# A change to a kernel

A Trainium2 kernel in Tile. Each change is traced through the code before it is run; then its result is given, and at the end why.

## The reference

~~~python
import numpy as np
import jax
import jax.numpy as jnp
def _softmax(x, axis=-1):
    return jax.nn.softmax(x, axis=axis)
def _gelu(x):
    return jax.nn.gelu(x, approximate=True)
def _silu(x):
    return jax.nn.silu(x)
def _sigmoid(x):
    return jax.nn.sigmoid(x)
def _layernorm(x, axis=-1, eps=1e-05):
    m = jnp.mean(x, axis=axis, keepdims=True)
    v = jnp.var(x, axis=axis, keepdims=True)
    return (x - m) / jnp.sqrt(v + eps)
def _scatter_add(tgt, idx, src, axis=0):
    return tgt.at[idx].add(src)
def _segment_sum(src, seg, n):
    return jax.ops.segment_sum(src, seg, n)
kernel_name = 'mk_gnn_preln_d1_gnn_r16_5f8bbf'
def setup_inputs(seed: int=0):
    np.random.seed(seed)
    _w = jnp.asarray
    def _rec_inputs():
        import jax
        import jax.numpy as jnp
        _gk = jax.random.key(seed)
        x = -0.0006008 + 1.001 * jax.random.normal(jax.random.fold_in(_gk, 1), (6250, 256), jnp.float32)
        src = jax.random.randint(jax.random.fold_in(_gk, 2), (100000,), 0, 6250, jnp.int32)
        dst = jnp.minimum((6250 * jax.random.uniform(jax.random.fold_in(_gk, 3), (100000,)) ** 2.0).astype(jnp.int32), 99999)
        _o = jnp.argsort(dst, stable=True)
        src = src[_o]
        dst = dst[_o]
        return (x, src, dst)
    x, src, dst = _rec_inputs()
    def _L0_gnn_setup():
        import jax, jax.numpy as jnp
        import numpy as np
        N_NODES = 625
        N_EDGES = 20000
        IN_F, HID_F, OUT_F = (256, 512, 256)
        def _glorot(key, shape):
            lim = np.sqrt(6.0 / (shape[0] + shape[1]))
            return jax.random.uniform(key, shape, jnp.float32, -lim, lim)
        def _sage_mean(h, src, dst, n, deg, W_self, W_neigh, b):
            msum = jax.ops.segment_sum(h[src], dst, num_segments=n)
            h_neigh = msum / jnp.clip(deg, 1.0)[:, None]
            return h @ W_self + h_neigh @ W_neigh + b
        def _sage_pool(h, src, dst, n, deg, W_pool, b_pool, W_self, W_neigh, b):
            hp = jax.nn.relu(h @ W_pool + b_pool)
            hmax = jax.ops.segment_max(hp[src], dst, num_segments=n)
            hmax = jnp.where(deg[:, None] > 0, hmax, 0.0)
            return h @ W_self + hmax @ W_neigh + b
        def _sage_gcn(h, src, dst, n, deg, W_neigh, b):
            msum = jax.ops.segment_sum(h[src], dst, num_segments=n)
            h_neigh = (msum + h) / (deg + 1.0)[:, None]
            return h_neigh @ W_neigh + b
        key = jax.random.key(seed)
        ks = jax.random.split(key, 16)
        inp = {'features': jax.random.normal(ks[0], (N_NODES, IN_F), jnp.float32), 'edge_src': jax.random.randint(ks[1], (N_EDGES,), 0, N_NODES, jnp.int32), 'edge_dst': jax.random.randint(ks[2], (N_EDGES,), 0, N_NODES, jnp.int32), 'W1_self': _glorot(ks[3], (IN_F, HID_F)), 'W1_neigh': _glorot(ks[4], (IN_F, HID_F)), 'b1': jnp.zeros((HID_F,), jnp.float32), 'W2_pool': _glorot(ks[5], (HID_F, HID_F)), 'b2_pool': jnp.zeros((HID_F,), jnp.float32), 'W2_self': _glorot(ks[6], (HID_F, HID_F)), 'W2_neigh': _glorot(ks[7], (HID_F, HID_F)), 'b2': jnp.zeros((HID_F,), jnp.float32), 'W3_neigh': _glorot(ks[8], (HID_F, HID_F)), 'b3': jnp.zeros((HID_F,), jnp.float32), 'W4_self': _glorot(ks[9], (HID_F, HID_F)), 'W4_neigh': _glorot(ks[10], (HID_F, HID_F)), 'b4': jnp.zeros((HID_F,), jnp.float32), 'W_fc': _glorot(ks[11], (HID_F, OUT_F)), 'b_fc': jnp.zeros((OUT_F,), jnp.float32)}
        return inp
    _L0_gnn_all = _L0_gnn_setup()
    _L0_gnn_in = {k: v for k, v in _L0_gnn_all.items() if k in ('W1_self', 'W1_neigh', 'b1', 'W2_pool', 'b2_pool', 'W2_self', 'W2_neigh', 'b2', 'W3_neigh', 'b3', 'W4_self', 'W4_neigh', 'b4', 'W_fc', 'b_fc')}
    del _L0_gnn_all
    return {'x': x, 'src': src, 'dst': dst, 'L0_gnn_W1_self': _L0_gnn_in['W1_self'], 'L0_gnn_W1_neigh': _L0_gnn_in['W1_neigh'], 'L0_gnn_b1': _L0_gnn_in['b1'], 'L0_gnn_W2_pool': _L0_gnn_in['W2_pool'], 'L0_gnn_b2_pool': _L0_gnn_in['b2_pool'], 'L0_gnn_W2_self': _L0_gnn_in['W2_self'], 'L0_gnn_W2_neigh': _L0_gnn_in['W2_neigh'], 'L0_gnn_b2': _L0_gnn_in['b2'], 'L0_gnn_W3_neigh': _L0_gnn_in['W3_neigh'], 'L0_gnn_b3': _L0_gnn_in['b3'], 'L0_gnn_W4_self': _L0_gnn_in['W4_self'], 'L0_gnn_W4_neigh': _L0_gnn_in['W4_neigh'], 'L0_gnn_b4': _L0_gnn_in['b4'], 'L0_gnn_W_fc': _L0_gnn_in['W_fc'], 'L0_gnn_b_fc': _L0_gnn_in['b_fc']}
def reference(x, src, dst, L0_gnn_W1_self, L0_gnn_W1_neigh, L0_gnn_b1, L0_gnn_W2_pool, L0_gnn_b2_pool, L0_gnn_W2_self, L0_gnn_W2_neigh, L0_gnn_b2, L0_gnn_W3_neigh, L0_gnn_b3, L0_gnn_W4_self, L0_gnn_W4_neigh, L0_gnn_b4, L0_gnn_W_fc, L0_gnn_b_fc):
    import jax
    import jax.numpy as jnp
    def _L0_gnn_ref(features, edge_src, edge_dst, W1_self, W1_neigh, b1, W2_pool, b2_pool, W2_self, W2_neigh, b2, W3_neigh, b3, W4_self, W4_neigh, b4, W_fc, b_fc):
        import jax, jax.numpy as jnp
        import numpy as np
        N_NODES = 625
        N_EDGES = 20000
        IN_F, HID_F, OUT_F = (256, 512, 256)
        def _glorot(key, shape):
            lim = np.sqrt(6.0 / (shape[0] + shape[1]))
            return jax.random.uniform(key, shape, jnp.float32, -lim, lim)
        def _sage_mean(h, src, dst, n, deg, W_self, W_neigh, b):
            msum = jax.ops.segment_sum(h[src], dst, num_segments=n)
            h_neigh = msum / jnp.clip(deg, 1.0)[:, None]
            return h @ W_self + h_neigh @ W_neigh + b
        def _sage_pool(h, src, dst, n, deg, W_pool, b_pool, W_self, W_neigh, b):
            hp = jax.nn.relu(h @ W_pool + b_pool)
            hmax = jax.ops.segment_max(hp[src], dst, num_segments=n)
            hmax = jnp.where(deg[:, None] > 0, hmax, 0.0)
            return h @ W_self + hmax @ W_neigh + b
        def _sage_gcn(h, src, dst, n, deg, W_neigh, b):
            msum = jax.ops.segment_sum(h[src], dst, num_segments=n)
            h_neigh = (msum + h) / (deg + 1.0)[:, None]
            return h_neigh @ W_neigh + b
        n = features.shape[0]
        deg = jax.ops.segment_sum(jnp.ones(edge_dst.shape[0], features.dtype), edge_dst, num_segments=n)
        h = _sage_mean(features, edge_src, edge_dst, n, deg, W1_self, W1_neigh, b1)
        h = _sage_pool(h, edge_src, edge_dst, n, deg, W2_pool, b2_pool, W2_self, W2_neigh, b2)
        h = _sage_gcn(h, edge_src, edge_dst, n, deg, W3_neigh, b3)
        h = _sage_mean(h, edge_src, edge_dst, n, deg, W4_self, W4_neigh, b4)
        return h @ W_fc + b_fc
    h = jnp.maximum(_layernorm(x, axis=-1), 0.0)
    x = x + _L0_gnn_ref(h, src, dst, L0_gnn_W1_self, L0_gnn_W1_neigh, L0_gnn_b1, L0_gnn_W2_pool, L0_gnn_b2_pool, L0_gnn_W2_self, L0_gnn_W2_neigh, L0_gnn_b2, L0_gnn_W3_neigh, L0_gnn_b3, L0_gnn_W4_self, L0_gnn_W4_neigh, L0_gnn_b4, L0_gnn_W_fc, L0_gnn_b_fc)
    return x
_drawn_inputs = setup_inputs
def setup_inputs(seed=0):
    import zlib
    import numpy as np
    out = dict(_drawn_inputs(seed))
    spreads = {'L0_gnn_b1': (0.0, 0.1),
     'L0_gnn_b2_pool': (0.0, 0.1),
     'L0_gnn_b2': (0.0, 0.1),
     'L0_gnn_b3': (0.0, 0.1),
     'L0_gnn_b4': (0.0, 0.1),
     'L0_gnn_b_fc': (0.0, 0.1)}
    factors = {}
    for name, (base, spread) in spreads.items():
        noise = np.random.default_rng([zlib.crc32(name.encode()), seed]).standard_normal(out[name].shape)
        drawn = base * np.exp(spread * noise) if base else spread * noise
        out[name] = jnp.asarray(drawn.astype(out[name].dtype))
    for name, factor in factors.items():
        out[name] = (out[name] * factor).astype(out[name].dtype)
    return out
~~~

## The kernel

This version passes the check below. Parts that the changes do not touch are left out, as marked.

~~~python
import math
from contextlib import ExitStack
import concourse.bass as bass
import concourse.tile as tile
from concourse import mybir
from concourse.masks import make_identity
from concourse._compat import with_exitstack
F32 = mybir.dt.float32
BF16 = mybir.dt.bfloat16
F16 = mybir.dt.float16
F8 = mybir.dt.float8e4
I32 = mybir.dt.int32
AF = mybir.ActivationFunctionType
ALU = mybir.AluOpType
AX = mybir.AxisListType
PSUM = bass.MemoryType.PSUM
DRAM = bass.MemoryType.DRAM
P = 128
EPS = 1e-5
PAD = 8191
G = 4
BLOCKS = (52, 100, 220, 180, 130, 100)
# ... lines 23 to 29 stand in the diff
EARLY_AT = 250
def _edges_below(n, E, N):
    f = math.sqrt(min(n, N) / N)
    return E * f, Z_SIGMA * math.sqrt(E * f * (1.0 - f))
def _edges_between(lo, hi, E, N):
    p = math.sqrt(min(hi, N) / N) - math.sqrt(lo / N)
    return E * p + Z_SIGMA * math.sqrt(E * p * (1.0 - p))
@with_exitstack
def kernel_body(ctx, tc, *aps):
    nc = tc.nc
    keep = ctx.enter_context(tc.tile_pool(name="keep", bufs=1))
    bad = keep.tile([P, 8], F32, name="bad")
    nc.vector.memset(bad, 0.0)
    flag = []
    def settle(fp, pp):
        worst = fp.tile([P, 1], F32, name="worst")
        nc.vector.tensor_reduce(worst, bad, AX.X, ALU.max)
        ones = fp.tile([P, P], F32, name="ones_f")
        nc.vector.memset(ones, 1.0)
        pw = pp.tile([P, 1], F32, name="pw_f")
        nc.tensor.matmul(pw, ones, worst, start=True, stop=True)
        odd = fp.tile([P, 1], F32, name="odd")
        nc.vector.tensor_scalar(odd, pw, 1.0, None, op0=ALU.min)
        oddI = fp.tile([P, 1], I32, name="oddI")
        nc.vector.tensor_copy(oddI, odd)
        flag.append(nc.values_load(oddI[:1, :1], min_val=0, max_val=1))
    fast_path(tc, bad, settle, *aps)
    general = flag[0]
    with tc.If(general > 0):
        general_path(tc, *aps)
@with_exitstack
def fast_path(
    ctx, tc, bad, settle, x, src, dst,
    W1_self, W1_neigh, b1, W2_pool, b2_pool, W2_self, W2_neigh, b2,
    W3_neigh, b3, W4_self, W4_neigh, b4, W_fc, b_fc, out,
):
    nc = tc.nc
    N, FI = x.shape
    E = src.shape[0]
    FH = W1_self.shape[1]
    FO = W_fc.shape[1]
    NT = (N + P - 1) // P
    NFULL = N // P
    NREM = N - NFULL * P
    NP = NT * P
    T = (E + P - 1) // P
    EP = T * P
    KI = FI // P
    KH = FH // P
    LG = 7
    assert NT % LG == 0 and FO == FI and 2 * FO == FH and E % 16 == 0 and sum(BLOCKS) == T
    JR = (T + P - 1) // P
    EX = JR * P * P
    NG = (T + G - 1) // G
    g_of = []
    for d in range(NT):
        m, s = _edges_below(d * P, E, N)
        m1, s1 = _edges_below((d + 1) * P, E, N)
        g0 = int(max(0.0, m - s) // (G * P)) if d else 0
        g1 = NG - 1 if d == NT - 1 else min(NG - 1, int((m1 + s1) // (G * P)))
        g_of.append((g0, g1))
    JC = g_of[HUB[0]][0] * G // P
    offs = [0]
    for tb in BLOCKS:
        offs.append(offs[-1] + tb * P)
    NB = len(BLOCKS)
    b_of = []
    for d in range(NT):
        m, s = _edges_below(d * P, E, N)
        m1, s1 = _edges_below((d + 1) * P, E, N)
        lo, hi = max(0.0, m - s) if d else 0.0, m1 + s1
        bl = [b for b in range(NB) if offs[b + 1] > lo and (offs[b] < hi or b == 0)]
        if d == NT - 1 and NB - 1 not in bl:
            bl.append(NB - 1)
        b_of.append((bl[0], bl[-1]))
    H1, H3, H4 = HUB
    WT = P // WIN
    NW = WT * H4
    assert H1 <= H3 <= H4 and NW + 1 <= 3 * P
    k_of = [math.ceil(_edges_between(w * WIN, (w + 1) * WIN, E, N) / P) for w in range(NW)]
# ... lines 110 to 796 left out
        d1, has = t(), t()
        nc.vector.tensor_scalar(d1, deg, 1.0, None, op0=ALU.add)
        nc.vector.reciprocal(rgcn, d1)
        nc.vector.tensor_scalar(has, deg, 0.0, None, op0=ALU.is_gt)
# ... lines 801 to 1066 left out
                        for _ in steps:
                            pass
                        top.close()
                        early_pool.append(
                            top.enter_context(tc.tile_pool(name="early3", bufs=1)))
                    if at <= EARLY_AT:
                        hub.advance(math.ceil(len(first) * max(0, at - 16) / (EARLY_AT - 16)))
                    else:
                        hub.advance(len(first) + math.ceil(
                            len(rest) * (at - EARLY_AT) / (T - 100 - EARLY_AT)))
                    early.advance(early.done + math.ceil(early.left() / 40))
                    if s0 + k > 2 and ends and next(ends[0], 0) == 0:
                        ends.pop(0)
                        tiles += [d for d in reversed(range(NT)) if b_of[d][0] == last_b]
                    if tiles and not ends and begun2 < NT * (at - FIRST_AT) / (T - 20 - FIRST_AT):
                        now.append(done2(tiles.pop(0)))
                        begun2 += 1
                    for g in list(now):
                        if next(g, 0) == 0:
                            now.remove(g)
                r0 = s0 // 2
                if s0 + n < tb:
                    t = t0 + s0 + 1
                    nc.vector.scalar_tensor_tensor(
                        X[:, 0, :], prev, same[:, t : t + 1], X[:, 0, :],
                        op0=ALU.mult, op1=ALU.max,
                    )
                    n = 1
                nc.sync.dma_start(
                    runs[b][r0 * P : (r0 + n) * P, :].rearrange("(g p) f -> p g f", p=P),
                    X[:, :n, :],
                )
            end = carry(b, prev)
            next(end)
            ends.append(end)
            last_b = b
        for _ in end:
            pass
        tiles += [d for d in reversed(range(NT)) if b_of[d][0] == 0]
        while tiles or now:
            if tiles and len(now) < 2:
                now.append(done2(tiles.pop(0)))
            for g in list(now):
                if next(g, 0) == 0:
                    now.remove(g)
        early.advance(len(early.work))
        nc.vector.tensor_scalar(most[:, : H1 * WT], most[:, : H1 * WT], less, None, op0=ALU.add)
        nc.vector.tensor_reduce(bad[:, 3:4], most, AX.X, ALU.max)
        nc.vector.tensor_scalar(bad[:, 3:4], bad[:, 3:4], 0.0, None, op0=ALU.is_gt)
    def stream(pool, chunks):
        got, wide = {}, {}
        where = {(d, s): i for i, (d, s0, s1) in enumerate(chunks) for s in range(s0, s1)}
        def load(i):
            if i >= len(chunks):
                return
            d, s0, s1 = chunks[i]
            got[i] = pool.tile([P, 7, P], F8, name="ac", bufs=5)
            t = got[i][:, : s1 - s0, :]
            nc.scalar.dma_start(t.bitcast(BF16), tab_a[d, :, s0:s1, :])
        def widen(i):
            if i < len(chunks):
                n = chunks[i][2] - chunks[i][1]
                wide[i] = pool.tile([P, 7, P], F32, name="af", bufs=3)
                nc.scalar.copy(wide[i][:, :n, :], got.pop(i)[:, :n, :])
        for i in range(4):
            load(i)
        widen(0)
        def block(d, s):
            i = where[d, s]
            if s == chunks[i][1]:
                load(i + 4)
                widen(i + 1)
            return wide[i][:, s - chunks[i][1], :]
        return block
    def resident(pool, table, F, s0, s1):
        zt = pool.tile([P, s1 - s0, F], F32, name=f"zt{s0}", bufs=1)
        nc.sync.dma_start(zt, table[s0 * P : s1 * P, :].rearrange("(c p) f -> p c f", p=P))
        return {s: zt[:, s - s0, :] for s in range(s0, s1)}
    with ExitStack() as on:
        psd = on.enter_context(tc.tile_pool(name="psd3", bufs=2, space=PSUM))
        psg = on.enter_context(tc.tile_pool(name="psg3", bufs=3, space=PSUM))
        zk = on.enter_context(tc.tile_pool(name="fz4", bufs=1))
        Z4 = {}
        z4_early = ((16, 23), (23, 30), (30, 37))
        z4_late = ((0, 7), (7, 14), (14, 16), (37, 44), (44, NT))
        with tc.tile_pool(name="fl3", bufs=2) as wk:
            def done3(d, acc):
                q = wk.tile([P, FH], F32, name="q", bufs=2)
                if d < H3:
                    nc.vector.tensor_add(q, acc, acc3[d])
                    nc.vector.scalar_tensor_tensor(q, q, rgcn[:, d : d + 1], qrow,
                                                   op0=ALU.mult, op1=ALU.add)
                else:
                    if d in Z3:
                        z = Z3[d]
                    else:
                        z = wk.tile([P, FH], F32, name="zown", bufs=2)
                        nc.sync.dma_start(z, tab_r[d * P : (d + 1) * P, :])
                        yield 1
                        yield 1
                        yield 1
                    nc.vector.tensor_add(acc, acc, z)
                    nc.vector.scalar_tensor_tensor(q, acc, rgcn[:, d : d + 1], qrow,
                                                   op0=ALU.mult, op1=ALU.add)
                nc.sync.dma_start(tab_s[d * P : (d + 1) * P, :], q[:, FO:])
                nc.sync.dma_start(xq[d * P : (d + 1) * P, :], q[:, :FO])
                yield 1
                for s0, s1 in z4_early:
                    if d == s1 - 1:
                        Z4.update(resident(zk, tab_s, FO, s0, s1))
            late = ((EARLY[1], 44), (44, NT), (0, EARLY[0]))
            Z3 = {}
            for s0, s1 in late:
                Z3.update(resident(wk, tab_r, FH, s0, s1))
            block = stream(wk, [(d, s0, s1) for d in range(H3) for s0, s1 in late])
            todo = []
            work = []
            for d in range(H3):
                work += dense([s for s0, s1 in late for s in range(s0, s1)], lambda s, d=d: block(d, s), lambda s: Z3[s], FH, psd,
                              lambda acc, d=d: todo.append(done3(d, acc)))
            sums(wk, psg, tab_r, FH, srcE, keyE, jb, H3, done3, 7, Hub(work), wait=14, todo=todo)
        settle(zk, on.enter_context(tc.tile_pool(name="flp", bufs=1, space=PSUM)))
        with tc.tile_pool(name="fl4", bufs=2) as wk:
            def done4(d, acc):
                n = P if d < NFULL else NREM
                xr = wk.tile([P, FI], F32, name="xr4", bufs=3)
                nc.scalar.dma_start(xr[:n, :], x[d * P : d * P + n, :])
                q = wk.tile([P, FO], F32, name="q4", bufs=3)
                nc.scalar.dma_start(q[:n, :], xq[d * P : d * P + n, :])
                yield 1
                yield 1
                yield 1
                nc.vector.tensor_add(xr[:n, :], xr[:n, :], q[:n, :])
                nc.vector.scalar_tensor_tensor(xr[:n, :], acc[:n, :], rmean[:n, d : d + 1],
                                               xr[:n, :], op0=ALU.mult, op1=ALU.add)
                nc.sync.dma_start(out[d * P : d * P + n, :], xr[:n, :])
            for s0, s1 in z4_late:
                Z4.update(resident(wk, tab_s, FO, s0, s1))
            order = [*z4_early, *z4_late]
            block = stream(wk, [(d, s0, s1) for d in range(H4) for s0, s1 in order])
            todo = []
            work = []
            for d in range(H4):
                work += dense([s for s0, s1 in order for s in range(s0, s1)],
                              lambda s, d=d: block(d, s), lambda s: Z4[s], FO, psd,
                              lambda acc, d=d: todo.append(done4(d, acc)))
            sums(wk, psg, tab_s, FO, srcE, keyE, jb, H4, done4, 14, Hub(work), wait=4, todo=todo)
@with_exitstack
def general_path(
    ctx: ExitStack,
    tc: tile.TileContext,
    x: bass.AP,
    src: bass.AP,
    dst: bass.AP,
    W1_self: bass.AP,
    W1_neigh: bass.AP,
    b1: bass.AP,
    W2_pool: bass.AP,
    b2_pool: bass.AP,
    W2_self: bass.AP,
    W2_neigh: bass.AP,
    b2: bass.AP,
    W3_neigh: bass.AP,
    b3: bass.AP,
    W4_self: bass.AP,
    W4_neigh: bass.AP,
    b4: bass.AP,
    W_fc: bass.AP,
# ... lines 1235 to 1242 left out
    NT = (N + P - 1) // P
# ... lines 1244 to 1279 left out
    before = const.tile([P, P], F32, name="before")
    nc.vector.tensor_scalar(before, diff, 0.0, None, op0=ALU.is_gt)
# ... lines 1282 to 1664 left out
            has = np_.tile([P, NT], F32, name="has")
# ... lines 1666 to 1770 left out
~~~

## The check

Each version is built for the chip and then run in the instruction-level simulator with its race detector on. The run must end, and the outputs must be finite and agree with the reference within bounds. A version can fail by a data race, a semaphore race, a deadlock, NaN or inf, wrong values, a read of memory that it has not written, or a refusal by the build. The simulator fills memory that was never written with NaN and refuses most reads of bytes that still belong to an earlier tile. Tile gives a tile its slot at its first write; tiles of one tag take their slots in the order in which the code first writes them, while other ready work may be reordered; a deadlock over slots is found when the kernel is built.

## Change 1, to the kernel above

~~~diff
--- before.py
+++ after.py
@@ -23,7 +23,7 @@
 PART0 = 45
 Z_SIGMA = 5.0
 WIN = 8
-HUB = (8, 16, 18)
+HUB = (10, 20, 22)
 EARLY = (6, 38)
 MADE_AT = 64
 FIRST_AT = 112
~~~

### Trace

1. The diff has one hunk: `HUB = (8, 16, 18)` becomes `(10, 20, 22)`. Through `H1, H3, H4 = HUB` it moves `NW`, `k_of`, the column range of `most`, the count of `acc3[d]` used, the loops `range(H3)` and `range(H4)`, the `H3`/`H4` arguments of `sums`, and the slabs read from `tab_a`. `EARLY`, `z4_early` and `z4_late` keep their literals.

2. Constants. N = 6250 gives NT = 49, NFULL = 48, NREM = 106. E = 100000 gives T = 782, and `BLOCKS` still sums to 782. NW = 16·22 = 352, so `NW + 1 <= 3 * P` reads 353 <= 384 and holds; 10 <= 20 <= 22 holds.

3. `JC = g_of[HUB[0]][0] * G // P`. For tile 8: about 40477 − 776 edges, over 512, is 77; 308 // 128 = 2. For tile 10: 45255 − 787 = 44468, over 512, is 86; 344 // 128 = 2. `JC` stays 2, so anything sized by it is unchanged.

4. `most[:, : H1 * WT]` now spans 160 columns, up from 128. Its declaration is left out. 160 is far below NW = 352 if it is sized by windows, but the printed lines do not settle that.

5. Space. Each `acc3[d]` of [P, FH] F32 would take 2048 bytes per partition, so four more would add 8 KiB if resident. The allocation is left out and the total cannot be formed. The PSUM pools `psd3` and `psg3` keep bufs 2 and 3 with the same FH = 512 width, one bank each.

6. The layer-3 stream: chunks are `(d, s0, s1)` for d in 0..19 over three `late` ranges, 60 chunks in place of 48. `dense` is given the same ranges (38..43, 44..48, 0..5) in the same order per d. `load(i + 4)` stops on `i >= len(chunks)`, and `widen` stops the same way. At the last chunk, 59, both stop. The stream order closes.

7. `done3` branches on `d < H3`. Tiles 16 to 19 formerly took the `else` branch, driven by `sums`; now they take the dense branch, reached through `todo.append(done3(d, acc))`. Their write is still `nc.sync.dma_start(tab_s[d * P : (d + 1) * P, :], q[:, FO:])`. Only the moment of writing has moved.

8. Who reads those rows first? In `done3`: `for s0, s1 in z4_early: if d == s1 - 1: Z4.update(resident(zk, tab_s, FO, s0, s1))`. For (16, 23) the trigger is d = 22, and `resident` reads rows 16·128 = 2048 to 23·128 = 2944. With H3 = 16, tiles 16..22 all came from `sums`, ending at 22, so one trigger covered them. `z4_late` holds exactly (0, 7), (7, 14), (14, 16), the old dense tiles, read after layer 3's `sums` returns.

9. Is d = 19 emitted before d = 22 now? `sums` starts at tile 20 and must move upward, since the passing triggers at 22, 29 and 36 need their predecessors done. The edge fraction at tile 20's start is sqrt(2560/6250) = 0.640 and at tile 22's end sqrt(2944/6250) = 0.686. Tile 22 therefore ends about 0.046/0.36, or 13 percent, into the pass. The dense work is a d-major list: tile 16 begins at 80 percent of it and tile 19 ends it. The `Hub` pacing inside `sums` is left out, but only a nearly complete drain in the first eighth would put tile 19 first. The separate late list for dense tiles points to spread pacing.

10. Can Tile repair that order? It tracks dependencies along the order in which the code emits accesses. A read emitted before the writes of rows 2048..2559 gets at most a write-after-read edge, which keeps the later writes behind the read. So the load of `zt16` takes bytes that layer 3 has not written.

11. The triggers at 29 and 36 cover 23..36, all still `sums` tiles, and close. Layer 4 uses `order` over all 49 blocks for d in 0..21; `tab_a`'s first dimension is in left-out lines. `Z4[16..19]` from the early load feeds the dense matmuls of layer 4 and so every hub output tile.

12. Weighing: the early read of `tab_s` rows 2048..2559 ahead of their write is near certain under any spread pacing, and in never-written DRAM it counts as an unwritten read; NaN in the outputs is the neighbouring form. A space refusal from growth in the left-out lines would come earlier but cannot be shown. The forecast is a read of memory not yet written.

Verdict before the run: it reads memory that it has not written, or goes out of bounds (chance of passing: 6 in 100).

### Result

The version produced NaN or inf.

~~~text
NonfiniteError: tab_s_68 has 131072 nan elements, 57.14285714285714%
~~~

## Trying a fix

Steps 8 to 10 found it: `H3 = 20` makes tiles 16 to 19 dense, but `(16, 23)` loads at d = 22. Their 4·128·256 = 131072 elements are 57.14 percent of seven blocks in `tab_s`. The slab boundary must follow `H3`, early and late.

~~~diff
--- before.py
+++ after.py
@@ -1148,6 +1148,6 @@
         zk = on.enter_context(tc.tile_pool(name="fz4", bufs=1))
         Z4 = {}
-        z4_early = ((16, 23), (23, 30), (30, 37))
-        z4_late = ((0, 7), (7, 14), (14, 16), (37, 44), (44, NT))
+        z4_early = ((H3, 23), (23, 30), (30, 37))
+        z4_late = ((0, 7), (7, 14), (14, H3), (37, 44), (44, NT))
         with tc.tile_pool(name="fl3", bufs=2) as wk:
             def done3(d, acc):
~~~

The trigger at 22 now reads only tiles 20 to 22, and 14 to 19 load after layer 3. The ranges still cover all 49 blocks once, at most seven wide. Four blocks, 4 KiB per partition, move from `zk` to layer 4's `wk`; their sum there is unchanged. A fault in layer 4 with 22 hub tiles could still be hidden, but likely the left-out tables follow `H4`, so a pass is expected. Chance of passing: 87 in 100.

The patched version passed the check.

The pass confirms that the literal 16 was the fault and that the moved slab fits in layer 4; it was not run on a chip. The patch cures the read with the new `HUB` intact. It gives up loading tiles 16 to 19 during layer 3. The literals 14 and 23 remain: an `H3` above 21 makes `(14, H3)` wider than the seven blocks of `ac`, and 23 would empty `(H3, 23)`.

## Why change 1 failed

The code decides this case: `resident(zk, tab_s, FO, s0, s1)` must be emitted after `done3` has written every row that it loads, because a write emitted later cannot feed an earlier load. Before the change the early ranges began at 16, which was `H3`, so the dense tiles lay in ranges loaded after layer 3's `sums`. Nothing but that equal literal protected the order.

On a chip (not run) the load would bring whatever lay in that DRAM into `Z4`, which feeds the dense matmuls of layer 4, so the output would be harmed.

The trace in hindsight. The forecast was right in its cause; the message reports it as NaN in a `tab_s` access rather than as a refused read. Step 8 decided it by setting the trigger at d = 22 against the rows of 16 to 22, and step 9 by placing dense tiles 16 to 19 later.

One slip, harmless: step 8 says "`z4_late` holds exactly (0, 7), (7, 14), (14, 16)", but it also holds (37, 44) and (44, NT).

Step 9 inferred the upward order of `sums` and the `Hub` pacing from left-out lines; the count of four missing tiles supports both. Steps 4 and 5 left `most` and the space open. The patched version passes with the same `HUB`, which settles them for the check.

To carry over. When a constant moves tiles from one producer path to another, check every hard-coded prefetch range whose trigger assumed that all its tiles came from the old path and were written by then.
